# A change to a kernel

A Trainium2 kernel in raw Bass. Each change is traced through the code before it is run; then its result is given, and at the end why.

## The inputs

The reference program's inputs, by name, type and shape:

~~~text
L0_attn_x: float32 [2, 1024, 128]
L0_attn_w_qkv: float32 [384, 128]
L0_attn_w_out: float32 [128, 128]
L0_attn_b_out: float32 [128]
L0_ffn_Wg: float32 [128, 8]
L0_ffn_w1: float32 [128, 512]
L0_ffn_w2: float32 [512, 128]
L1_attn_in_proj_w: float32 [512, 128]
L1_attn_in_proj_b: float32 [512]
L1_attn_conv_w: float32 [256, 1, 4]
L1_attn_conv_b: float32 [256]
L1_attn_x_proj_w: float32 [40, 256]
L1_attn_dt_proj_w: float32 [256, 8]
L1_attn_dt_proj_b: float32 [256]
L1_attn_A_log: float32 [256, 16]
L1_attn_D_param: float32 [256]
L1_attn_out_proj_w: float32 [128, 256]
L1_attn_out_proj_b: float32 [128]
L1_ffn_w_up: float32 [512, 128]
L1_ffn_w_down: float32 [128, 512]
~~~

## The kernel

This version passes the check below. Parts that the changes do not touch are left out, as marked.

~~~python
from contextlib import ExitStack
import concourse.bass as bass
from concourse import mybir
F32 = mybir.dt.float32
BF16 = mybir.dt.bfloat16
ALU = mybir.AluOpType
ACT = mybir.ActivationFunctionType
AX = mybir.AxisListType
P = 128
CH = 512
TPC = CH // P
LN_EPS = 1e-5
# ... lines 13 to 15 left out
def macaron_kernel(nc, x_in, w_qkvT, w_outT, b_out, Wg, w1, w2, in_wT, in_b, conv_w, conv_b,
                   xp_wT, dt_wT, dt_b, A_log, D_param, op_wT, op_b, upT, downT, out):
    B, L, D = x_in.shape
    T = B * L
    NT = T // P
    NC = T // CH
    TPB = L // P
    E = Wg.shape[1]
    DFF = w1.shape[1]
    KB = DFF // P
    H, HD, WIN = 16, 8, 64
# ... lines 27 to 36 left out
    with ExitStack() as ctx:
        def sb(name, shape, dt=F32):
            return ctx.enter_context(nc.sbuf_tensor(name, shape, dt))
        def sem(name):
            return ctx.enter_context(nc.semaphore(name))
        x = sb("x", [P, NT * D])
        wproj = sb("wproj", [P, 4 * P + 2 * DI])
        wqkv, wo, win = wproj[:, 0:3 * P], wproj[:, 3 * P:4 * P], wproj[:, 4 * P:]
# ... lines 45 to 49 left out
        wdn = sb("wdn", [P, KB, P])
# ... lines 51 to 80 left out
        xn, xT = xnT[:, 0:CH], xnT[:, CH:2 * CH]
        rows = sb("rows", [P, NS, L])
        crep, brep = rows[:, 0:12, :], rows[:, 12:16, :]
        shared = rows[:, :, :].rearrange("p n l -> p (n l)")
        def home(at, *dims):
            size = 1
            for d in dims:
                size *= d
            names = "abcd"[:len(dims)]
            flat = shared[:, at:at + size]
            if len(dims) == 1:
# ... lines 92 to 98 stand in the diff
        topd = sb("topd", [P, TPC, 8])
        tope = sb("tope", [P, TPC, 8])
        gz = sb("gz", [P, 8, TPC])
        g12 = sb("g12", [P, TPC, 2])
        gn = sb("gn", [P, TPC, 2])
        gs = sb("gs", [P, TPC])
        asum = sb("asum", [P, 2])
        thr = sb("thr", [P, 4])
        qraw = ssum
        qm = home(8192, HPG, T)
        mask1 = home(4608, P).bitcast(BF16).rearrange("p (f k) -> p f k", f=2)
        smax = sb("smax", [P, H])
        rden = sb("rden", [P, H])
        cx = sb("cx", [P, H, HD])
        cxT = sb("cxT", [P, P])
        xb = home(7680, 2, HV, DC - 1 + CH)
        cacc = [home(9744, HV, CH), home(10768, HV, CH)]
        u = sb("u", [P, HV, T])
        g = sb("g", [P, HV, T])
        s3 = [sb(f"s3{b}", [KS3, L], BF16) for b in range(2)]
        delta = sb("delta", [P, B * HV, L])
        va = home(4736, 2, 2 * TPC, H * (HD + 1)).rearrange("p c w (h e) -> p c w h e", e=HD + 1)
        ssub = g[:, 0, :].rearrange("p (j n) -> p j n", j=JG)
# ... lines 122 to 128 stand in the diff
        hC = [sb(f"hC{i}", [P, L]) for i in range(4)]
        ysb = sb("ysb", [P, L])
        xdbc = [ysb, wmoe]
        c_dram = nc.dram_tensor("c_rows", [B, 2 * NS, L], F32, kind="Internal")
        bk01 = ctx.enter_context(nc.psum_tensor("bk01", [P, 1024], F32))
        bk2345 = ctx.enter_context(nc.psum_tensor("bk2345", [P, 2048], F32))
        bk23, bk45 = bk2345[:, 0:1024], bk2345[:, 1024:2048]
        bank = [bk01[:, 0:512], bk01[:, 512:1024], bk23[:, 0:512], bk23[:, 512:1024]]
        bk67 = ctx.enter_context(nc.psum_tensor("bk67", [P, 1024], F32))
        psT, bank5 = bk45[:, 0:512], bk45[:, 512:1024]
        psG, psQ = bk67[:, 0:512], bk67[:, 512:1024]
        psD = [psQ, bank5]
        w_in = sem("w_in")
        x_inp = [sem(f"x_inp{c}") for c in range(NC)]
        w_gate, w_up, w_down = sem("w_gate"), sem("w_up"), sem("w_down")
        set_pool = sem("set_pool")
        set_attn = sem("set_attn")
        set_ssm = sem("set_ssm")
        set_front = sem("set_front")
        set_pool_step = sem("set_pool_step")
        set_act = sem("set_act")
# ... lines 150 to 155 stand in the diff
                "ln_step": sem(name + "_lnstep"),
                "nscale": sem(name + "_nscale") if ternary else None,
                "root": sem(name + "_root"),
                "xn": sem(name + "_xn"),
                "xpose": sem(name + "_xpose"),
            }
        class Ffn:
            def __init__(self, name, ternary, w_up, w_down, func):
                self.ternary, self.w_up, self.w_down, self.func = ternary, w_up, w_down, func
                self.ln = layer_norm_semaphores(name, ternary)
                self.xn, self.xpose = self.ln["xn"], self.ln["xpose"]
                self.xT = sem(name + "_xT")
                self.up = sem(name + "_up")
                self.h = sem(name + "_h")
                self.gstep = sem(name + "_gstep")
                self.down = sem(name + "_down")
                self.xupd = sem(name + "_xupd")
# ... lines 173 to 178 stand in the diff
                    self.rms = sem(name + "_rms")
                else:
                    self.logit = sem(name + "_logit")
                    self.topd = sem(name + "_topd")
                    self.tope = sem(name + "_tope")
                    self.scale = sem(name + "_scale")
        moe0 = Ffn("moe0", False, w1s, w2s, ACT.Relu)
        moe1 = Ffn("moe1", False, w1s, w2s, ACT.Relu)
        ter0 = Ffn("ter0", True, wup, wdn, ACT.Gelu)
        ter1 = Ffn("ter1", True, wup, wdn, ACT.Gelu)
        at = {k: sem("at_" + k) for k in (
            "full", "free", "qm", "bias", "s", "max", "sub", "p", "pt", "pts", "pv", "rden", "cx", "cxt", "cxs", "op", "xupd")} | layer_norm_semaphores("at")
        m1 = {k: sem("m1_" + k) for k in (
            "xT", "proj", "xb", "tap", "cstep", "conv", "u", "g")} | layer_norm_semaphores("m1")
        m2 = {k: sem("m2_" + k) for k in (
            "xp", "xdbc", "hi", "rest", "mid", "s3", "dt", "delta", "zc", "du0", "du", "B", "dBu", "dBup", "dA", "scan", "hC", "sum", "y", "yg", "op", "xupd", "bias", "hClast")}
        c_out = [sem(f"c_out{b}") for b in range(B)]
# ... lines 196 to 206 left out
            def link(ins):
                count[0] += 1
                ins.then_inc(s, 1)
                eng.wait_ge(s, base + count[0])
            return link
        LN_DVE = {False: 1, True: 4}
        def ln_stats(dve, r, idx, tok0, nt, ternary):
            link = stepper(dve, r["ln_step"], idx * LN_DVE[ternary])
# ... lines 215 to 221 left out
        def ln_apply(dve, r, idx, tok0, nt, ternary):
            dve.wait_ge(r["root"], 2 * idx + 2)
            scale = powers[:, 0:nt]
            if ternary:
                link = stepper(dve, r["ln_step"], idx * LN_DVE[ternary] + 1)
                link(nc.vector.tensor_tensor(rr[:, 0:nt], powers[:, TPC:TPC + nt], powers[:, 0:nt], ALU.mult))
                carry_wait_vector()
                nc.vector.tensor_scalar(rr[:, 0:nt], rr[:, 0:nt], RMS_EPS, None, ALU.add).then_inc(r["ln_step"], 1)
                dve.wait_ge(r["ln_step"], idx * LN_DVE[ternary] + 3)
                nc.vector.reciprocal(sd[:, 0:nt], rr[:, 0:nt]).then_inc(r["ln_step"], 1)
                dve.wait_ge(r["ln_step"], idx * LN_DVE[ternary] + 4)
# ... lines 233 to 241 left out
        def ln_pool(pool, r, idx, nt, ternary):
            pool.wait_ge(r["stats"], idx + 1)
            last = nc.gpsimd.tensor_tensor(veps[:, 0:nt], mv[:, 0:nt, 1], lneps[:, 0:nt], ALU.add)
            n = nt
            if ternary:
                last = nc.gpsimd.tensor_tensor(veps[:, TPC:2 * TPC], mv[:, :, 1], zeros[:, 0:TPC], ALU.add)
# ... lines 248 to 251 left out
        class Norm:
            def __init__(self, r, ternary, ready, before):
                self.r, self.ternary, self.ready, self.before = r, ternary, ready, before
            def first(self, dve, c):
                dve.wait_ge(*self.ready(c))
                ln_stats(dve, self.r, c, c * CH, TPC, self.ternary)
            def second(self, dve, c):
                if c == 0 and self.before:
                    dve.wait_ge(*self.before)
                ln_apply(dve, self.r, c, c * CH, TPC, self.ternary)
            def root(self, pool, c):
                ln_pool(pool, self.r, c, TPC, self.ternary)
        n_moe0 = Norm(moe0.ln, False, lambda c: (x_inp[c], 16), None)
        n_at = Norm(at, False, lambda c: (moe0.xupd, c + 1), (moe0.xpose, NC))
        n_moe1 = Norm(moe1.ln, False, lambda c: (at["xupd"], TPC * (c + 1)), (at["xpose"], NC))
        n_ter0 = Norm(ter0.ln, True, lambda c: (moe1.xupd, c + 1), (moe1.xpose, NC))
        n_m1 = Norm(m1, False, lambda c: (ter0.xupd, c + 1), (ter0.xpose, NC))
        n_ter1 = Norm(ter1.ln, True, lambda c: (m2["xupd"], c + 1), (m1["xpose"], NC))
# ... lines 270 to 294 left out
        def ffn_vector(dve, f, n, following, between=None, begun=False):
            def gate(c):
                link = stepper(dve, f.gstep, c * 8)
                dve.wait_ge(f.logit, c + 1)
                if f is moe0 and c == 2:
# ... lines 300 to 307 left out
                link(nc.vector.tensor_reduce(gz[:, 0, :], tope[:, :, :], AX.X, ALU.add))
# ... lines 309 to 312 left out
                link(nc.vector.tensor_tensor(gz[:, 2, :], g12[:, :, 0], g12[:, :, 1], ALU.add))
# ... lines 314 to 318 left out
                nc.vector.tensor_tensor(gs[:, :], gn[:, :, 0], gn[:, :, 1], ALU.add).then_inc(f.scale, 1)
            def mean_square(c):
                dve.wait_ge(f.ssq, c + 1)
                nc.vector.tensor_scalar(gz[:, 0, :], psG[:, 0:TPC], 1.0 / DFF, None, ALU.mult).then_inc(f.gsum, 1)
            def rms(c):
                link = stepper(dve, f.gstep, c * 2)
                dve.wait_ge(f.rms, c + 1)
                link(nc.vector.tensor_scalar(gz[:, 2, :], gz[:, 1, :], RMS_EPS, 2.0, ALU.add, ALU.mult))
                link(nc.vector.reciprocal(gs[:, :], gz[:, 2, :]))
            def update(c):
                dve.wait_ge(f.down, c + 1)
                if not f.ternary:
                    dve.wait_ge(f.scale, c + 1)
                for i in range(TPC):
                    at_ = c * CH + i * D
                    last = nc.vector.scalar_tensor_tensor(out=xs(at_, D), in0=psD[c % 2][:, i * D:(i + 1) * D],
                                                          scalar=gs[:, i:i + 1], in1=xs(at_, D),
                                                          op0=ALU.mult, op1=ALU.add)
                last.then_inc(f.xupd, 1)
# ... lines 338 to 347 stand in the diff
                else:
                    advance(dve, n, following, c)
                    gate(c)
                update(c)
                if f is moe0 and c == 0:
# ... lines 353 to 359 stand in the diff
            pool.wait_ge(f.sq, 2 * c + 2)
            if c > 0:
                pool.wait_ge(f.ssq, c)
            nc.gpsimd.tensor_tensor(ssum[:, :], hsq[:, 0, :], hsq[:, 2, :], ALU.add).then_inc(f.ssum, 1)
        def ffn_root(pool, f, c):
            pool.wait_ge(f.gsum, c + 1)
            nc.gpsimd.tensor_tensor(gz[:, 1, :], gz[:, 0, :], half[:, 0:TPC], ALU.pow).then_inc(f.rms, 1)
        def transposes(pe, r, xT_s, idx, before=None):
            pe.wait_ge(r["xn"], idx + 1)
            if idx > 0:
# ... lines 370 to 372 left out
            for i in range(TPC):
                last = nc.tensor.transpose(psT[:, i * P:(i + 1) * P], xn[:, i * P:(i + 1) * P], ident[:, :])
            last.then_inc(r["xpose"], 1)
        def logits_of(f, c, i):
            to = bank[0] if f is moe1 and c == 0 else psG
            return to[:, i * 8:(i + 1) * 8]
        def up_block(pe, f, k):
            nc.tensor.matmul(bank[k][:, :], f.w_up[:, k * P:(k + 1) * P], xT[:, :],
                             start=True, stop=True).then_inc(f.up, 1)
        def down_block(pe, f, c, k):
            pe.wait_ge(f.h, c * KB + k + 1)
            for i in range(TPC):
                last = nc.tensor.matmul(psD[c % 2][:, i * P:(i + 1) * P], hT[:, k, i * P:(i + 1) * P],
                                        f.w_down[:, k, :], start=(k == 0 and i == 0), stop=(k == KB - 1),
                                        skip_group_check=True)
            return last
        def ffn_tensor(pe, f, following, psG_free, psD_free, ahead=None, begun=False):
            def up(c):
                pe.wait_ge(f.xT, c + 1)
                if not f.ternary:
# ... lines 393 to 396 left out
                    if f is moe0 and c == 2:
                        pe.wait_ge(set_dve_step, 1)
                        nc.tensor.matmul(psG[:, 64:66], ones[:, :], asum[:, :], start=True, stop=True)
                    if f is moe0 and c == 0:
# ... lines 401 to 404 left out
                    last.then_inc(f.logit, 1)
                if f is moe0 and c == 0:
                    pe.wait_ge(w_up, 16)
                for k in range(KB):
                    up_block(pe, f, k)
            def down(c):
                if c > 1:
                    pe.wait_ge(f.xupd, c - 1)
                elif psD_free:
                    pe.wait_ge(*psD_free(c))
# ... lines 415 to 420 stand in the diff
                last.then_inc(f.down, 1)
            def token_sums(c):
                pe.wait_ge(f.ssum, c + 1)
                if c > 0:
                    pe.wait_ge(f.gsum, c)
                elif psG_free:
                    pe.wait_ge(*psG_free)
                for i in range(TPC):
                    last = nc.tensor.matmul(psG[:, i:i + 1], ssum[:, i * P:(i + 1) * P], ones[:, 0:1],
                                            start=True, stop=True)
                last.then_inc(f.ssq, 1)
            for c in range(int(begun), NC):
                up(c)
                if f.ternary and c > 0:
                    token_sums(c - 1)
                if c + 1 < NC:
                    transposes(pe, f.ln, f.xT, c + 1)
                elif following:
                    following(pe)
# ... lines 440 to 446 stand in the diff
            if used:
                act.wait_ge(*used)
            nc.scalar.copy(xT[:, :], psT).then_inc(xT_s, 1)
        def take_up(act, f, c, k):
            act.wait_ge(f.up, c * KB + k + 1)
            nc.scalar.activation(hT[:, k, :], bank[k][:, :], f.func).then_inc(f.h, 1)
        def ffn_scalar(act, f, following, begun=False):
            if f.ternary:
                nc.scalar.preload_act_table(f.func)
# ... lines 456 to 467 stand in the diff
                    following(act)
                if not f.ternary:
                    act.wait_ge(f.topd, c + 1)
                    nc.scalar.activation(tope[:, :, :], topd[:, :, :], ACT.Exp).then_inc(f.tope, 1)
# ... lines 472 to 478 stand in the diff
            chunk = x[:, c * CH:(c + 1) * CH].rearrange("p (t d) -> p t d", d=D)
# ... lines 480 to 486 stand in the diff
            last.then_inc(at["qm"], 1)
        def attn_vector(dve):
            def soften(t, j):
                s3d = bank[j][:, :].rearrange("p (a k) -> p a k", a=HPG)
                if j == 0:
                    dve.wait_ge(at["s"], t + 1)
                nc.vector.tensor_reduce(smax[:, j * HPG:(j + 1) * HPG], s3d, AX.X, ALU.max).then_inc(at["max"], 1)
                dve.wait_ge(at["max"], t * JG + j + 1)
                m = smax[:, j * HPG:(j + 1) * HPG].rearrange("p (a o) -> p a o", o=1).to_broadcast([P, HPG, P])
                if t > 0:
# ... lines 497 to 499 left out
            def context(t):
                dve.wait_ge(at["pv"], t * JG + JG)
                nc.vector.reciprocal(rden[:, :], psO[:, :, HD]).then_inc(at["rden"], 1)
# ... lines 503 to 505 left out
                nc.vector.tensor_tensor(cx[:, :, :], psO[:, :, 0:HD],
                                        rden[:, :].rearrange("p (h o) -> p h o", o=1).to_broadcast([P, H, HD]),
                                        ALU.mult).then_inc(at["cx"], 1)
            def update(t):
                dve.wait_ge(at["op"], t + 1)
                dve.wait_ge(at["bias"], t // TPC + 1)
                nc.vector.tensor_tensor(xs(t * D, D), psP, xs(t * D, D), ALU.add).then_inc(at["xupd"], 1)
# ... lines 513 to 534 left out
                if t == NT - 1:
                    n_moe1.first(dve, 1)
                    n_moe1.second(dve, 1)
            context(NT - 1)
            update(NT - 1)
        def transpose_first(pe):
            pe.wait_ge(at["xn"], 1)
            pe.wait_ge(moe0.xT, NC)
            for i in range(TPC):
                last = nc.tensor.transpose(psT[:, i * P:(i + 1) * P], xn[:, i * P:(i + 1) * P], ident[:, :])
            last.then_inc(at["xpose"], 1)
# ... lines 546 to 584 stand in the diff
                    pe.wait_ge(at["sub"], t * JG - JG + j + 1)
                first = int(t % TPB == 0)
                nc.tensor.matmul(bank[j][:, :].rearrange("p (a k) -> p a k", a=HPG), identb[:, :],
                                 mask1[:, first:first + 1, :].to_broadcast([P, HPG, P]),
# ... lines 589 to 595 stand in the diff
                    for s in range(2):
                        for j in range(JG):
                            last = nc.tensor.matmul(bank[j][64 * s:64 * s + 64, a * P:(a + 1) * P],
                                                    qm[32 * j:32 * j + 32, a, t * P + 64 * s:t * P + 64 * s + 64],
                                                    kT[32 * j:32 * j + 32, b, r * P + 64 * s:r * P + 64 * s + P],
                                                    start=False, stop=True, skip_group_check=True)
                last.then_inc(at["s"], 1)
            def prob_t(t, j):
                pe.wait_ge(at["p"], t * JG + j + 1)
# ... lines 605 to 611 stand in the diff
                last.then_inc(at["pt"], 1)
# ... lines 613 to 620 stand in the diff
                    h = j * HPG + a
                    for s in range(2):
                        last = nc.tensor.matmul(psO[64 * s:64 * s + 64, h, :],
                                                pT[:, j, a * P + 64 * s:a * P + 64 * s + 64],
                                                va[:, t // TPC % 2, 2 * (t % TPC) + s, h, :], start=True, stop=True)
# ... lines 626 to 632 stand in the diff
            def expert_up(k):
                pe.wait_ge(moe1.xT, 1)
                pe.wait_ge(at["sub"], NT * JG - JG + k + 1)
                up_block(pe, moe1, k)
            def expert_logits():
                pe.wait_ge(moe1.h, 1)
                for i in range(TPC):
                    last = nc.tensor.matmul(logits_of(moe1, 0, i), xT[:, i * P:(i + 1) * P], wg[:, :],
                                            start=True, stop=True)
                last.then_inc(moe1.logit, 1)
            def context_t(t):
                pe.wait_ge(at["cx"], t + 1)
                nc.tensor.transpose(psX, cx[:, :, :].rearrange("p h e -> p (h e)"), ident[:, :]).then_inc(at["cxt"], 1)
            def project(t):
                pe.wait_ge(at["cxs"], t + 1)
                nc.tensor.matmul(psP, cxT[:, :], wo[:, :], start=True, stop=True).then_inc(at["op"], 1)
            pe.wait_ge(set_attn, 1)
            for j in range(JG):
                if j == 3:
# ... lines 652 to 659 stand in the diff
                if ahead and i == 1:
                    transpose_x(c + 1)
# ... lines 662 to 668 stand in the diff
                prob_t(t, 1)
                if t > 0:
                    project(t - 1)
                if t + 1 < NT:
                    mask_scores(t + 1, 0)
                    mask_scores(t + 1, 1)
                if t == NT - 1:
                    expert_up(0)
# ... lines 677 to 684 stand in the diff
                    scores(t + 1)
                if t == NT - 2:
                    expert_transposes()
                if t == NT - 1:
                    expert_up(1)
                values(t, 0)
                values(t, 1)
                prob_t(t, 3)
                if t == NT - 1:
                    expert_up(2)
                values(t, 2)
                values(t, 3)
            expert_up(3)
            expert_logits()
            pe.wait_ge(at["pts"], NT * JG - 1)
            transposes(pe, moe1.ln, moe1.xT, 1)
            down_block(pe, moe1, 0, 0)
            down_block(pe, moe1, 0, 1)
            context_t(NT - 1)
            down_block(pe, moe1, 0, 2)
            project(NT - 1)
# ... lines 706 to 718 stand in the diff
                    last.then_inc(at["free"], 1)
                    return
                if c > 1:
# ... lines 722 to 738 stand in the diff
            def probs_t(t, j):
                act.wait_ge(at["pt"], t * JG + j + 1)
                if t > 0:
                    act.wait_ge(at["pv"], t * JG - JG + j + 1)
                nc.scalar.copy(pT[:, j, :], psPT[j % 2]).then_inc(at["pts"], 1)
            def copy_ctx(t):
                act.wait_ge(at["cxt"], t + 1)
                if t > 0:
                    act.wait_ge(at["op"], t)
                nc.scalar.copy(cxT[:, :], psX).then_inc(at["cxs"], 1)
            take_q(0)
            take_k(0)
            for t in range(NT):
                c, i = t // TPC, t % TPC
                ahead = c + 1 < NC
                if t == NT - 1:
                    act.wait_ge(moe1.xpose, 1)
                    act.wait_ge(moe0.up, NC * KB)
# ... lines 757 to 766 stand in the diff
                    take_x(c + 1)
# ... lines 768 to 774 stand in the diff
                probs_t(t, 1)
                probs(t, 3)
# ... lines 777 to 784 stand in the diff
            take_up(act, moe1, 0, 0)
            take_up(act, moe1, 0, 1)
            probs_t(NT - 1, 3)
            take_up(act, moe1, 0, 2)
            take_up(act, moe1, 0, 3)
            copy_ctx(NT - 1)
        CPB = L // CH
        PROJ = 2 * HV
        xp_of = [bk67, bk01]
        def conv_chunk(dve, c, r, norm=None):
# ... lines 795 to 797 left out
            for k in range(1, DC):
                for h in range(HV):
                    last = nc.vector.scalar_tensor_tensor(out=acc[:, h, :], in0=xb[:, r, h, k:k + CH],
                                                          scalar=cw[:, h, k:k + 1], in1=acc[:, h, :],
                                                          op0=ALU.mult, op1=ALU.add)
# ... lines 803 to 815 left out
        def in_proj(pe, c):
            pe.wait_ge(m1["xT"], c + 1)
            if c == 0:
                pe.wait_ge(ter0.h, NC * KB)
            for k in range(PROJ):
# ... lines 821 to 824 left out
                nc.tensor.matmul(bank[k][:, :], win[:, k * P:(k + 1) * P], xT[:, :],
# ... lines 826 to 842 left out
        def take_conv_in(act, c):
            r = c % CPB
            if r > 0:
                act.wait_ge(m1["xb"], c * HV)
                for h in range(HV):
                    nc.scalar.copy(xb[:, r, h, 0:DC - 1], xb[:, r - 1, h, CH:CH + DC - 1])
            for h in range(HV):
# ... lines 850 to 852 left out
                nc.scalar.activation(xb[:, r, h, DC - 1:], bank[h][:, :], ACT.Identity,
# ... lines 854 to 862 left out
        def take_gate(act, c):
            for h in range(HV):
                act.wait_ge(m1["proj"], c * PROJ + HV + h + 1)
                nc.scalar.activation(g[:, h, bass.ds(c * CH, CH)], bank[HV + h][:, :], ACT.Silu,
# ... lines 867 to 872 left out
        def take_xdbc(act, b):
            act.wait_ge(m2["xp"], b + 1)
            act.wait_ge(set_xdbc, 1)
            nc.scalar.copy(xdbc[b][0:KS3 + RK, :], xp_of[b][0:KS3 + RK, :]).then_inc(m2["xdbc"], 1)
# ... lines 877 to 888 left out
        UNITS = [(b, h) for b in range(B) for h in range(HV)]
# ... lines 890 to 897 left out
        def ssm2_vector(dve):
            def spread_times_du(k):
                if on_pool(k):
                    return
                dve.wait_ge(m2["B"], k + 1 - pooled(k))
# ... lines 903 to 917 left out
            for k in range(STEPS):
# ... lines 919 to 928 left out
                nc.vector.tensor_tensor_scan(hst[k % 3][:, :], dA[k % 2][:, :], dBu[k % 3][:, :], 0.0,
                                             ALU.mult, ALU.add).then_inc(m2["scan"], 1)
# ... lines 931 to 938 left out
            def out_add(c):
# ... lines 940 to 942 left out
                nc.vector.tensor_tensor(xs(c * CH, CH), dA[b][:, r * CH:(r + 1) * CH], xs(c * CH, CH), ALU.add
                                        ).then_inc(m2["xupd"], 1)
# ... lines 945 to 955 left out
        def ssm2_pool(pool):
            def out_bias(b):
                batch = x[:, b * L:(b + 1) * L].rearrange("p (t d) -> p t d", d=D)
                nc.gpsimd.tensor_tensor(batch, batch, bop[:, :].rearrange("p (o d) -> p o d", o=1).to_broadcast([P, TPB, D]),
                                        ALU.add).then_inc(m2["bias"], 1)
# ... lines 961 to 985 left out
            for b in range(B):
# ... lines 987 to 1003 left out
        def ssm2_tensor(pe):
# ... lines 1005 to 1031 left out
            def spread_B(k):
# ... lines 1033 to 1045 left out
                last.then_inc(m2["B"], 1)
# ... lines 1047 to 1051 left out
            def add_state(k):
# ... lines 1053 to 1056 left out
                if k == 0:
                    pe.wait_ge(m2["s3"], B)
# ... lines 1059 to 1100 left out
            transposes(pe, ter1.ln, ter1.xT, 0)
            out_proj(3)
        def ssm2_scalar(act):
            def take_hi(b):
                nc.scalar.copy(s3[b][:, :], xp_of[b][0:KS3, :]).then_inc(m2["hi"], 1)
            def take_mid(b):
                act.wait_ge(m2["rest"], 2 * b + 1)
                nc.scalar.copy(s3[b][0:4 * NS, :], xp_of[b][0:4 * NS, :]).then_inc(m2["mid"], 1)
            def take_lo(b):
                act.wait_ge(m2["rest"], 2 * b + 2)
                nc.scalar.copy(s3[b][0:2 * NS, :], xp_of[b][0:2 * NS, :]).then_inc(m2["s3"], 1)
            def take_z(i):
                act.wait_ge(m2["dt"], i + 1)
                nc.scalar.copy(delta[:, i, :], z_of[i][:, :]).then_inc(m2["zc"], 1)
# ... lines 1115 to 1122 left out
            def take_sum(i):
# ... lines 1124 to 1129 left out
                nc.scalar.copy(ysb[:, :], bk01[:, :]).then_inc(m2["y"], 1)
# ... lines 1131 to 1169 left out
        def magnitudes(dve):
            dve.wait_ge(w_in, 16 * len(loads))
            link = stepper(dve, set_dve_step, 0)
            nc.vector.tensor_reduce(asum[:, 0:1], wup[:, :], AX.X, ALU.add, apply_absolute_value=True)
            link(nc.vector.tensor_reduce(asum[:, 1:2], wdn[:, :, :], AX.XY, ALU.add, apply_absolute_value=True))
# ... lines 1175 to 1191 left out
        loads = [
            (wqkv[:, :], w_qkvT), (wo[:, :], w_outT), (bo[:, :], b_out.rearrange("(o n) -> o n", o=1).to_broadcast([P, P])),
# ... lines 1194 to 1200 left out
        ]
        xpv = xp_wT.rearrange("(h p) n -> p h n", p=P)
        for r in range(3):
            loads.append((wx[:, :, r * 2 * NS:(r + 1) * 2 * NS], xpv[:, :, RK:RK + 2 * NS]))
        loads.append((wx[:, :, KS3:KS3 + RK], xpv[:, :, 0:RK]))
        block = ctx.enter_context(nc.Block())
        @block.sync
        def _(sp):
            for c in range(NC):
                sp.dma_start(x[:, c * CH:(c + 1) * CH].rearrange("p (t d) -> p t d", d=D),
# ... lines 1211 to 1216 stand in the diff
            rows_out(0)
            for q in range(STEPS // 4):
                i = q // 4
                b = UNITS[i][0]
                if q == 0:
                    sp.wait_ge(c_out[0], 16)
                if q == 1:
                    sp.wait_ge(m1["u"], NC)
                if q == 3:
                    rows_out(1)
                if i == HV and q % 4 == 0:
                    sp.wait_ge(c_out[1], 16)
                if q >= 3:
                    sp.wait_ge(m2["hC"], 4 * (q - 3) + 4)
                group = c_dram[b, NS + q % 4 * 4:NS + q % 4 * 4 + 4, :].rearrange("(o n) l -> o n l", o=1)
                sp.dma_start(crep[:, q % 3 * 4:q % 3 * 4 + 4, :], group.to_broadcast([P, 4, L])).then_inc(c_rep[q % 3], 16)
                if i % HV == 0 and q % 2 == 0 and q % 4 < 4:
                    half_ = q % 4 // 2
                    if b > 0:
                        sp.wait_ge(m2["dBup"], pooled((i - 1) * NS + 8 * half_ + 8))
                    group = c_dram[b, 0:NS, :].rearrange("(o n e) l -> o n e l", o=1, e=4)[:, 2 * half_:2 * half_ + 2, 3, :]
                    sp.dma_start(brep[:, 2 * half_:2 * half_ + 2, :], group.to_broadcast([P, 2, L])).then_inc(b_rep[half_], 16)
            for c in range(NC):
                sp.wait_ge(ter1.xupd, c + 1)
                sp.dma_start(x_dst[:, c * TPC:(c + 1) * TPC, :],
                             x[:, c * CH:(c + 1) * CH].rearrange("p (t d) -> p t d", d=D)).then_inc(out_done, 16)
            sp.wait_ge(out_done, 16 * NC)
        @block.gpsimd
        def _(pool):
# ... lines 1246 to 1259 left out
            link(nc.gpsimd.memset(identb[:, :], 0.0))
            select(identb[:, :], ALU.not_equal, 1.0, 0, [[-1, P]], 1)
            link(nc.gpsimd.memset(qmask[:, :], HD ** -0.5))
            for j in range(JG):
                select(qmask[32 * j:32 * j + 32, :], ALU.is_ge, 0.0, 0, [[-HD, HPG]], 1)
            for j in range(JG):
                select(qmask[32 * j:32 * j + 32, :], ALU.is_ge, 0.0, HD - 1, [[HD, HPG]], -1)
            link(nc.gpsimd.memset(mask1[:, :, :], 0.0))
            for s in range(2):
                select(mask1[64 * s:64 * s + 64, :, :], ALU.is_gt, MASKED, 0, [[0, 2], [1, P]], -1)
# ... lines 1270 to 1276 stand in the diff
                n_at.root(pool, c)
            attn_bias(pool, 0)
            link(nc.gpsimd.memset(xdbc[0][:, :], 1.0))
            link(nc.gpsimd.memset(minusb[:, :], 0.0))
            select(minusb[:, :], ALU.not_equal, -1.0, 0, [[-1, 4 * NS]], 1)
            link(nc.gpsimd.memset(sel[:, :, :], 0.0))
            for r in range(2):
                select(sel[:, :, :], ALU.not_equal, 1.0, -2 * NS * r, [[-1, NS], [0, P]], 1)
            nc.gpsimd.affine_select(out=sel[:, :, :], in_=sel[:, :, :], compare_op=ALU.not_equal, fill=1.0,
                                    base=-4 * NS, pattern=[[-1, NS], [0, P]],
# ... lines 1287 to 1300 left out
            for c in range(NC):
                ffn_pool(pool, ter0, c)
                if c + 3 < NC:
                    n_ter0.root(pool, c + 3)
                else:
                    n_m1.root(pool, c + 3 - NC)
                ffn_root(pool, ter0, c)
            n_m1.root(pool, NC - 1)
            pool.wait_ge(w_in, 16 * len(loads))
            pool.wait_ge(m1["xn"], NC)
            ssm2_pool(pool)
# ... lines 1312 to 1318 stand in the diff
        @block.scalar
        def _(act):
            act.dma_start(wg[:, :], Wg).then_inc(w_gate, 16)
            act.dma_start(w1s[:, :], w1).then_inc(w_up, 16)
            act.dma_start(w2s[:, :, :], w2.rearrange("(k p) n -> p k n", p=P)).then_inc(w_down, 16)
            act.preload_act_table(ACT.Exp)
            copy_xT(act, moe0.ln, moe0.xT, 0, None)
            ffn_scalar(act, moe0, take_first)
            attn_scalar(act)
            ffn_scalar(act, moe1, lambda act: copy_xT(act, ter0.ln, ter0.xT, 0, (moe1.up, NC * KB)), begun=True)
            ffn_scalar(act, ter0, lambda act: copy_xT(act, m1, m1["xT"], 0, (ter0.up, NC * KB)))
# ... lines 1330 to 1333 left out
            copy_xT(act, ter1.ln, ter1.xT, 0, (m2["delta"], len(UNITS)))
            ffn_scalar(act, ter1, None)
        @block.vector
        def _(dve):
            dve.wait_ge(set_pool, 1)
            lead(dve, n_moe0)
            ffn_vector(dve, moe0, n_moe0, n_at)
            attn_vector(dve)
            ffn_vector(dve, moe1, n_moe1, n_ter0, begun=True)
            ffn_vector(dve, ter0, n_ter0, n_m1, ssm1_first)
            ssm1_vector(dve)
            ssm2_vector(dve)
            ffn_vector(dve, ter1, n_ter1, None)
        @block.tensor
        def _(pe):
            pe.wait_ge(set_pool, 1)
            for r in range(3):
                nc.tensor.matmul(bank[r % 4][:, :].rearrange("p (a k) -> p a k", a=TPC), ident[:, :],
                                 ident[:, :].rearrange("p (o k) -> p o k", o=1).to_broadcast([P, TPC, P]),
                                 start=True, stop=True)
            transposes(pe, moe0.ln, moe0.xT, 0)
            ffn_tensor(pe, moe0, transpose_first, None, None)
            attn_tensor(pe)
            ffn_tensor(pe, moe1, lambda pe: transposes(pe, ter0.ln, ter0.xT, 0, (moe1.xT, NC)), (at["xupd"], NT), None,
                       begun=True)
            pe.wait_ge(set_dve_step, 8)
            ffn_tensor(pe, ter0, lambda pe: transposes(pe, m1, m1["xT"], 0, (ter0.xT, NC)), (moe1.topd, NC),
                       lambda c: (moe1.xupd, c + 3), lambda pe: in_proj(pe, 0))
# ... lines 1362 to 1365 left out
            ffn_tensor(pe, ter1, None, (m2["xupd"], NC), lambda c: (m2["xupd"], NC))
# ... lines 1367 to 1397 left out
~~~

## The check

Each version is built for the chip and then run in the instruction-level simulator with its race detector on. The run must end, and the outputs must be finite and agree with the reference within bounds. A version can fail by a data race, a semaphore race, a deadlock, NaN or inf, wrong values, a read of memory that it has not written, or a refusal by the build. The simulator fills memory that was never written with NaN and refuses most reads of bytes that still belong to an earlier tile.

## Change 1, to the kernel above

~~~diff
--- before.py
+++ after.py
@@ -92,7 +92,7 @@
                 return flat
             return flat.rearrange(f"p ({' '.join(names)}) -> p {' '.join(names)}", **dict(zip(names, dims)))
         hT = home(0, KB, CH)
-        hsq = home(2048, KB, CH)
+        hsq2 = [home(2048, KB, CH), home(4608, KB, CH)]
         aw = home(4096, DFF)
         ssum = home(7104, CH)
         top = sb("top", [P, TPC, 8])
@@ -122,7 +122,7 @@
         pT = g[:, 1, :].rearrange("p (j n) -> p j n", j=JG)
         spare = delta[:, :, :].rearrange("p i l -> p (i l)")
         kT = spare[:, 0:B * (64 + L)].rearrange("p (b n) -> p b n", b=B)
-        xw = spare[:, 2304:2304 + 2 * (64 + CH)].rearrange("p (c n) -> p c n", c=2)
+        xw = spare[:, 2304:2304 + 2 * CH].rearrange("p (c n) -> p c n", c=2)
         du = [sb(f"du{i}", [P, L]) for i in range(2)]
         dBu = [sb(f"dBu{i}", [P, L]) for i in range(3)]
         hst = [sb(f"hst{i}", [P, L]) for i in range(3)]
@@ -150,6 +150,7 @@
         set_dve = sem("set_dve")
         set_dve_step = sem("set_dve_step")
         out_done = sem("out_done")
+        v_shift = [sem(f"v_shift{q}") for q in range(2)]
         def layer_norm_semaphores(name, ternary=False):
             return {
                 "stats": sem(name + "_stats"),
@@ -173,6 +174,7 @@
                 if ternary:
                     self.hsq = sem(name + "_hsq")
                     self.sq = sem(name + "_sq")
+                    self.last = sem(name + "_last")
                     self.ssum = sem(name + "_ssum")
                     self.ssq = sem(name + "_ssq")
                     self.gsum = sem(name + "_gsum")
@@ -338,10 +340,15 @@
             for c in range(NC):
                 if f.ternary:
                     advance_two(dve, n, following, c)
+                    if f is ter1 and c == NC - 2:
+                        last_pair(dve, f, 0)
                     mean_square(c)
                     if between and c == NC - 1:
                         between(dve)
                     rms(c)
+                    if f is ter1 and c == NC - 2:
+                        last_pair(dve, f, 2)
+                        last_total(dve, f)
                 elif begun and c == 0:
                     n.first(dve, 2)
                     gate(c)
@@ -353,7 +360,17 @@
                     magnitudes(dve)
                 if f is moe0 and c == 2:
                     ternary_weights(dve, 0)
+        def last_pair(dve, f, k):
+            hsq = hsq2[(NC - 1) % 2]
+            dve.wait_ge(f.hsq, (NC - 1) * KB + k + 2)
+            nc.vector.tensor_tensor(hsq[:, k, :], hsq[:, k, :], hsq[:, k + 1, :], ALU.add).then_inc(f.last, 1)
+        def last_total(dve, f):
+            hsq = hsq2[(NC - 1) % 2]
+            dve.wait_ge(f.last, 2)
+            dve.wait_ge(f.ssq, NC - 1)
+            nc.vector.tensor_tensor(ssum[:, :], hsq[:, 0, :], hsq[:, 2, :], ALU.add).then_inc(f.ssum, 1)
         def ffn_pool(pool, f, c):
+            hsq = hsq2[c % 2]
             for k in range(0, KB, 2):
                 pool.wait_ge(f.hsq, c * KB + k + 2)
                 nc.gpsimd.tensor_tensor(hsq[:, k, :], hsq[:, k, :], hsq[:, k + 1, :], ALU.add).then_inc(f.sq, 1)
@@ -415,6 +432,8 @@
                 if f is moe0 and c == 0:
                     pe.wait_ge(w_down, 16)
                 for k in range(KB):
+                    if f is ter1 and c == NC - 1 and k == KB - 1:
+                        token_sums(c)
                     last = down_block(pe, f, c, k)
                     if f is moe0 and c == NC - 1 and k == 1:
                         attn_first(pe)
@@ -440,7 +459,7 @@
                 down(c)
             if ahead:
                 ahead(pe)
-            if f.ternary:
+            if f is ter0:
                 token_sums(NC - 1)
         def copy_xT(act, r, xT_s, idx, used):
             act.wait_ge(r["xpose"], idx + 1)
@@ -456,12 +475,11 @@
             for c in range(NC):
                 for k in range(0 if c > 0 or not begun else KB, KB):
                     take_up(act, f, c, k)
-                if f.ternary:
-                    if c > 0:
-                        act.wait_ge(f.ssum, c)
-                    for k in range(KB):
+                    if f.ternary:
+                        if c > 1:
+                            act.wait_ge(f.ssum, c - 1)
                         act.wait_ge(f.h, c * KB + k + 1)
-                        nc.scalar.activation(hsq[:, k, :], hT[:, k, :], ACT.Square).then_inc(f.hsq, 1)
+                        nc.scalar.activation(hsq2[c % 2][:, k, :], hT[:, k, :], ACT.Square).then_inc(f.hsq, 1)
                 if c + 1 < NC:
                     copy_xT(act, f.ln, f.xT, c + 1, (f.up, (c + 1) * KB))
                 elif following:
@@ -472,7 +490,15 @@
         psO = bk67[:, 0:H * (HD + 1)].rearrange("p (h e) -> p h e", e=HD + 1)
         psP, psX = bk67[:, 160:160 + P], bk67[:, 288:288 + P]
         psPT = [psT, bank5]
-        psV = [psQ, bank5]
+        def shifted(c):
+            return 16 * (2 + c % 2) * (c // 2 + 1)
+        def shift_values(sp, c):
+            b = c % 2
+            sp.wait_ge(at["free"], 4 * c + 4)
+            sp.dma_start(va[64:128, b, 0:2 * TPC:2, :, :], va[0:64, b, 1:2 * TPC:2, :, :]).then_inc(v_shift[b], 16)
+            sp.dma_start(va[0:64, b, 2:2 * TPC:2, :, :], va[64:128, b, 1:2 * TPC - 1:2, :, :]).then_inc(v_shift[b], 16)
+            if b == 1:
+                sp.dma_start(va[0:64, b, 0:1, :, :], va[64:128, 0, 2 * TPC - 1:2 * TPC, :, :]).then_inc(v_shift[b], 16)
         def attn_bias(pool, c):
             pool.wait_ge(w_in, 16 * len(loads))
             pool.wait_ge(at["xn"], c + 1)
@@ -480,7 +506,7 @@
             nc.gpsimd.tensor_tensor(chunk, chunk, bo[:, :].rearrange("p (o d) -> p o d", o=1).to_broadcast([P, TPC, D]),
                                     ALU.add).then_inc(at["bias"], 1)
         def attn_queries(pool, c):
-            pool.wait_ge(at["free"], 5 * c + 2)
+            pool.wait_ge(at["free"], 4 * c + 2)
             for a in range(HPG):
                 last = nc.gpsimd.tensor_tensor(qm[:, a, c * CH:(c + 1) * CH], qraw[:, :],
                                                qmask[:, a:a + 1].to_broadcast([P, CH]), ALU.mult)
@@ -546,39 +572,35 @@
         def take_first(act):
             act.wait_ge(set_attn, 1)
             act.wait_ge(at["xpose"], 1)
-            nc.scalar.copy(xw[:, 0, 64:64 + CH], psT).then_inc(at["free"], 1)
+            nc.scalar.copy(xw[:, 0, :], psT).then_inc(at["free"], 1)
         def attn_first(pe):
             pe.wait_ge(w_in, 16 * len(loads))
             pe.wait_ge(moe0.xupd, NC - 1)
             pe.wait_ge(at["free"], 1)
-            nc.tensor.matmul(psQ, wqkv[:, 0:P], xw[:, 0, 64:64 + CH], start=True, stop=True).then_inc(at["full"], 1)
+            nc.tensor.matmul(psQ, wqkv[:, 0:P], xw[:, 0, :], start=True, stop=True).then_inc(at["full"], 1)
             pe.wait_ge(moe0.h, NC * KB)
-            nc.tensor.matmul(bank[3][:, :], wqkv[:, P:2 * P], xw[:, 0, 64:64 + CH], start=True, stop=True
+            nc.tensor.matmul(bank[3][:, :], wqkv[:, P:2 * P], xw[:, 0, :], start=True, stop=True
                              ).then_inc(at["full"], 1)
         def attn_tensor(pe):
             def transpose_x(c):
                 pe.wait_ge(at["xn"], c + 1)
-                pe.wait_ge(at["free"], 5 * c)
+                pe.wait_ge(at["free"], 4 * c)
                 for i in range(TPC):
                     last = nc.tensor.transpose(psQ[:, i * P:(i + 1) * P], xn[:, i * P:(i + 1) * P], ident[:, :])
                 last.then_inc(at["xpose"], 1)
             def project_q(c):
-                pe.wait_ge(at["free"], 5 * c + 1)
-                nc.tensor.matmul(psQ, wqkv[:, 0:P], xw[:, c % 2, 64:64 + CH], start=True, stop=True
+                pe.wait_ge(at["free"], 4 * c + 1)
+                nc.tensor.matmul(psQ, wqkv[:, 0:P], xw[:, c % 2, :], start=True, stop=True
                                  ).then_inc(at["full"], 1)
             def project_k(c):
-                pe.wait_ge(at["free"], 5 * c + 2)
-                nc.tensor.matmul(psQ, wqkv[:, P:2 * P], xw[:, c % 2, 64:64 + CH], start=True, stop=True
+                pe.wait_ge(at["free"], 4 * c + 2)
+                nc.tensor.matmul(psQ, wqkv[:, P:2 * P], xw[:, c % 2, :], start=True, stop=True
                                  ).then_inc(at["full"], 1)
-            def project_v(c, p):
-                if c == 0 and p == 1:
-                    pe.wait_ge(moe0.xupd, NC)
-                else:
-                    pe.wait_ge(at["free"], 5 * c + 3 + p)
+            def project_v(c):
+                pe.wait_ge(at["free"], 4 * c + 3)
                 for n in range(4):
-                    at_ = (4 * p + n) * 64
-                    last = nc.tensor.matmul(psV[int(c == 0 and p == 1)][:, n * P:(n + 1) * P], xw[:, c % 2, at_:at_ + P], wqkv[:, 2 * P:3 * P],
-                                            start=True, stop=True)
+                    last = nc.tensor.matmul(psQ[:, n * P:(n + 1) * P], xw[:, c % 2, n * P:(n + 1) * P],
+                                            wqkv[:, 2 * P:3 * P], start=True, stop=True)
                 last.then_inc(at["full"], 1)
             def mask_scores(t, j):
                 if t > 0:
@@ -589,7 +611,7 @@
                                  start=True, stop=False, skip_group_check=True)
             def scores(t):
                 c, b, r = t // TPC, t // TPB, t % TPB
-                pe.wait_ge(at["free"], 5 * c + 3)
+                pe.wait_ge(at["free"], 4 * c + 3)
                 if c > 0:
                     pe.wait_ge(at["qm"], c)
                 for a in range(HPG):
@@ -605,7 +627,7 @@
                 if t * JG + j >= 2:
                     pe.wait_ge(at["pts"], t * JG + j - 1)
                 elif j == 1:
-                    pe.wait_ge(at["free"], 5)
+                    pe.wait_ge(moe0.xupd, NC)
                 for a in range(HPG):
                     last = nc.tensor.transpose(psPT[j % 2][:, a * P:(a + 1) * P], ssub[:, j, a * P:(a + 1) * P],
                                                ident[:, :])
@@ -613,8 +635,9 @@
             def values(t, j):
                 pe.wait_ge(at["pts"], t * JG + j + 1)
                 if j == 0:
-                    c, i = t // TPC, t % TPC
-                    pe.wait_ge(at["free"], 5 * c + 4 + i // 2)
+                    c = t // TPC
+                    pe.wait_ge(at["free"], 4 * c + 4)
+                    pe.wait_ge(v_shift[c % 2], shifted(c))
                     if t > 0:
                         pe.wait_ge(at["xupd"], t)
                 for a in range(HPG):
@@ -626,7 +649,7 @@
                 last.then_inc(at["pv"], 1)
             def expert_transposes():
                 pe.wait_ge(moe1.xn, 1)
-                pe.wait_ge(at["free"], 5 * NC)
+                pe.wait_ge(at["free"], 4 * NC)
                 for i in range(TPC):
                     last = nc.tensor.transpose(psQ[:, i * P:(i + 1) * P], xn[:, i * P:(i + 1) * P], ident[:, :])
                 last.then_inc(moe1.xpose, 1)
@@ -652,8 +675,7 @@
                     pe.wait_ge(at["free"], 3)
                 mask_scores(0, j)
             scores(0)
-            project_v(0, 0)
-            project_v(0, 1)
+            project_v(0)
             for t in range(NT):
                 c, i = t // TPC, t % TPC
                 ahead = c + 1 < NC
@@ -662,7 +684,7 @@
                 if ahead and i == 2:
                     project_k(c + 1)
                 if ahead and i == 3:
-                    project_v(c + 1, 1)
+                    project_v(c + 1)
                 prob_t(t, 0)
                 if t > 0:
                     context_t(t - 1)
@@ -677,8 +699,6 @@
                 prob_t(t, 2)
                 if ahead and i == 1:
                     project_q(c + 1)
-                if ahead and i == 2:
-                    project_v(c + 1, 0)
                 if t + 1 < NT:
                     mask_scores(t + 1, 2)
                     mask_scores(t + 1, 3)
@@ -706,13 +726,10 @@
             down_block(pe, moe1, 0, 3).then_inc(moe1.down, 1)
         def attn_scalar(act):
             def take_x(c):
-                if c % (NC // B) > 0:
-                    act.wait_ge(at["free"], 5 * c - 4)
-                    nc.scalar.copy(xw[:, c % 2, 0:64], xw[:, 1 - c % 2, CH:CH + 64])
                 act.wait_ge(at["xpose"], c + 1)
-                nc.scalar.copy(xw[:, c % 2, 64:64 + CH], psQ).then_inc(at["free"], 1)
+                nc.scalar.copy(xw[:, c % 2, :], psQ).then_inc(at["free"], 1)
             def take_q(c):
-                act.wait_ge(at["full"], 4 * c + 1)
+                act.wait_ge(at["full"], 3 * c + 1)
                 if c == 0:
                     for a in range(HPG):
                         last = nc.scalar.activation(qm[:, a, 0:CH], psQ, ACT.Copy, scale=qmask[:, a:a + 1])
@@ -722,17 +739,17 @@
                     act.wait_ge(at["qm"], c - 1)
                 nc.scalar.copy(qraw[:, :], psQ).then_inc(at["free"], 1)
             def take_k(c):
-                act.wait_ge(at["full"], 4 * c + 2)
+                act.wait_ge(at["full"], 3 * c + 2)
                 b, r = c // (NC // B), c % (NC // B)
                 nc.scalar.copy(kT[:, b, 64 + r * CH:64 + (r + 1) * CH], psQ if c > 0 else bank[3][:, :]
                                ).then_inc(at["free"], 1)
-            def take_v(c, p):
-                act.wait_ge(at["full"], 4 * c + 3 + p)
+            def take_v(c):
+                act.wait_ge(at["full"], 3 * c + 3)
                 if c >= 2:
                     act.wait_ge(at["pv"], (c - 1) * TPC * JG)
-                nc.scalar.copy(va[:, c % 2, 4 * p:4 * p + 4, :, 0:HD],
-                               psV[int(c == 0 and p == 1)].rearrange("p (w h e) -> p w h e", w=4, e=HD)
-                               ).then_inc(at["free"], 1)
+                    act.wait_ge(v_shift[(c - 1) % 2], shifted(c - 1))
+                nc.scalar.copy(va[:, c % 2, 1:2 * TPC:2, :, 0:HD],
+                               psQ.rearrange("p (w h e) -> p w h e", w=4, e=HD)).then_inc(at["free"], 1)
             def probs(t, j):
                 act.wait_ge(at["sub"], t * JG + j + 1)
                 nc.scalar.activation(ssub[:, j, :], ssub[:, j, :], ACT.Exp).then_inc(at["p"], 1)
@@ -757,10 +774,9 @@
                     nc.scalar.copy(xT[:, :], psQ).then_inc(moe1.xT, 1)
                 if t > 0:
                     probs_t(t - 1, 3)
+                if t == 0:
+                    take_v(0)
                 probs(t, 0)
-                if t == 0:
-                    take_v(0, 0)
-                    take_v(0, 1)
                 probs(t, 1)
                 probs_t(t, 0)
                 if ahead and i == 1:
@@ -768,7 +784,7 @@
                 if ahead and i == 2:
                     take_k(c + 1)
                 if ahead and i == 3:
-                    take_v(c + 1, 1)
+                    take_v(c + 1)
                 if t > 0:
                     copy_ctx(t - 1)
                 probs(t, 2)
@@ -777,8 +793,6 @@
                 probs_t(t, 2)
                 if ahead and i == 1:
                     take_q(c + 1)
-                if ahead and i == 2:
-                    take_v(c + 1, 0)
                 if t == 0:
                     act.wait_ge(w_in, 16 * len(loads))
                     nc.scalar.activation(aneg[:, :], alog[:, :], ACT.Exp).then_inc(set_act, 1)
@@ -1211,6 +1225,8 @@
                              x_src[:, c * TPC:(c + 1) * TPC, :]).then_inc(x_inp[c], 16)
             for dst, src in loads:
                 sp.dma_start(dst, src).then_inc(w_in, 16)
+            for c in range(NC):
+                shift_values(sp, c)
             def rows_out(b):
                 sp.wait_ge(m2["xdbc"], b + 1)
                 sp.dma_start(c_dram[b], xdbc[b][4 * NS:6 * NS, :]).then_inc(c_out[b], 16)
@@ -1270,7 +1286,6 @@
             for s in range(2):
                 select(mask1[64 * s:64 * s + 64, :, :], ALU.is_ge, MASKED, 64, [[0, 2], [-1, P]], 1)
             link(nc.gpsimd.memset(mask1[0:64, 1, 0:64], MASKED))
-            link(nc.gpsimd.memset(xw[:, :, 0:64], 0.0))
             link(nc.gpsimd.memset(kT[:, :, 0:64], 0.0))
             nc.gpsimd.memset(va[:, :, :, :, :], 1.0).then_inc(set_attn, 1)
             for c in range(2):
@@ -1312,7 +1327,8 @@
             for c in range(3):
                 n_ter1.root(pool, c)
             for c in range(NC):
-                ffn_pool(pool, ter1, c)
+                if c < NC - 1:
+                    ffn_pool(pool, ter1, c)
                 if c + 3 < NC:
                     n_ter1.root(pool, c + 3)
                 ffn_root(pool, ter1, c)
~~~

### Trace

1. The diff in order.
- `hsq` becomes `hsq2 = [home(2048..), home(4608..)]`; `xw` shrinks to two runs of CH.
- New semaphores are `v_shift[0..1]` and, per ternary Ffn, `last`.
- ter1's last chunk sums its squares on the vector engine (`last_pair`, `last_total`); `ffn_pool` picks `hsq2[c % 2]`; the pool skips ter1's chunk NC-1.
- ter1's last `token_sums` moves inside `down`; ter0 keeps it after the loop.
- Squares interleave with `take_up` and wait one chunk later.
- V is projected once per chunk into odd windows of `va`; `shift_values` fills even windows by DMA on the sync queue. `free` goes 5 to 4 per chunk, `full` 4 to 3, `psV` goes, and `take_v(0)` moves ahead of `probs(0, 0)`.
- The memset of `xw[:, :, 0:64]` goes.

2. Sizes: psum `bk01` [P, 1024] copied to `ysb` [P, L] gives L = 1024. Two `va` halves, two `kT` batches and `c % (NC // B)` fit B = 2, T = 2048, NC = 4, TPC = 4, JG = 4, KB = 4. `xw` ends at 2304 + 1024 = 3328, inside `spare` of 4096; `kT` ends at 2176. No SBUF growth comes from `hsq2`, which is a view of `rows`.

3. Do the windows hold the right tokens? Window w = 2i+s takes keys from r*P + 64*s in the 64-padded `kT`, so it covers chunk tokens 64w-64 to 64w+64. Odd w = 2i+1 is tokens 128i to 128i+128, which is exactly `xw[:, c % 2, n * P:(n + 1) * P]` into `1:2 * TPC:2`. Even w = 2i needs its upper half from window 2i+1's lower half: the first DMA, windows 0,2,4,6 from 1,3,5,7. Its lower half comes from window 2i-1's upper half: the second DMA, 2,4,6 from 1,3,5. Window 0 of an odd chunk takes window 7 of half 0: the third DMA. Shapes match (4, 3 and 1 windows), and the last two dims carry the ones column along.

4. Window 0, lower half, of even chunks (t = 0 and 8) is written by nobody except `memset(va, 1.0)`; formerly it held zeros. `mask1[:, 1]` for `t % TPB == 0` puts MASKED on partitions 0:64, columns 0:64, which are those keys. Their probability has to vanish already, since the ones column fed the denominator before the change. Finite times zero: values hold.

5. Are `free` and `full` consistent? `take_first` gives free 1, `take_q(0)` 2, `take_k(0)` 3, `take_v(0)` 4. For c = 1: x at t = 1 gives 5, q 6, k at t = 2 gives 7, v at t = 3 gives 8. Waits 4c+1, 4c+2, 4c+3, 4c+4 and 16 for `expert_transposes` agree. `full`: q 3c+1, k 3c+2, v 3c+3 agree.

6. psQ and bank5. `project_v(0)` waits free 3, past the read in `take_q(0)`. `transpose_x(1)` waits free 4. Bank5 held moe0's chunk 3; `prob_t(0, 1)` now waits `moe0.xupd, NC`, which covers its read by `update(3)`. `take_x(c)` overwrites `xw[c % 2]`; its last reader is `project_v(c-2)`, and the scalar queue already waited on that `full` in `take_v(c-2)`. The dropped halo copy takes its own wait with it.

7. `v_shift` races. `shifted` gives 32, 48, 64, 96, matching two DMAs per even chunk and three per odd chunk, so each wait needs every increment issued so far. Can chunk 2's DMAs fill the wait for 32? They need free 12, from `take_v(2)`, which waits pv 16, after `values` of tiles 0 to 3 passed 32. Chunk 3 needs `take_v(3)`, with pv 32, after tiles 4 to 7 passed 48; the scalar queue passed 48 in `take_v(2)`.

8. Reuse of `va`. `take_v(2)` overwrites half 0's odd windows; readers are chunk 0's two DMAs, tiles 0 to 3, which waited for those DMAs (pv 16), and chunk 1's third DMA (`v_shift[1]` 48). `take_v(3)` overwrites half 1; pv 32 covers tiles 4 to 7, which waited for chunk 1's DMAs. Even windows are written after free 4c+4, behind the same pv waits. The three DMAs of one chunk touch disjoint bytes: reads in odd windows, writes in even ones. The DMA page of the Trainium skill says that only the full increment means the data landed; the waits are for full sums.

9. Does the sync queue block anything? Every load is issued before `shift_values`, and what follows waits for m2. At t = 0, `take_v(0)` needs only `project_v(0)`, which is issued before `prob_t(0, 0)`. `take_v(2)` at t = 7 needs chunk 1's shift, released at t = 3. No cycle.

10. `hsq2[1]` spans 4608 to 6656, over `mask1` (4608 to 4736) and `va` (to 7040), not `aw` (4096 to 4608) or `ssum` (7104). ter0's squares follow ter0's `up` on the tensor queue, which comes after every `values` and its `v_shift` wait. The region is also `crep` slot 1 (rows 4 to 7). The DMA at q = 1 waits `m1["u"], NC`; its chunk 3 projection is issued after ter0's last `token_sums`, which waited on the pool's last sum. At ter1, `up` comes after `out_proj(3)`; the internals of `out_proj` are left out, but `hT` at slot 0 already needs the same finished scan.

11. Squares wait `ssum >= c - 1` for c > 1: chunk 2 waits 1, chunk 3 waits 2, meaning chunks 0 and 1 were summed. That is the previous owner of `hsq2[c % 2]`. Overwriting `hT` is safe against the reads of `down(c-1)` because `up(c)` follows it in the tensor queue.

12. ter1's vector part at c = 2: `last_pair(0)` waits hsq 14, squares (3,0) and (3,1). Can that deadlock ahead of `mean_square(2)`? Those need `up(3)`, which the tensor queue issues before `token_sums(2)`; as `mean_square(2)` needs `token_sums(2)`, the norm of chunk 3 must already precede it on the vector queue. `advance_two`'s body is left out, yet it is the only call between. `down(2)`, in front of `up(3)`, waits xupd 1, from `update(0)`. `rms(2)` needs the pool's `ffn_root(2)`, after `ffn_pool(2)` with ssq 2. `last_pair(2)` waits hsq 16; the scalar queue needs only ssum 2. All clear.

13. `ssum` now has two incrementers. `token_sums(2)` waits 3; the vector increment comes after `ssq, NC - 1`, which `token_sums(2)` posts. So 3 is met by the pool alone, and the buffer is free for the overwrite. `f.last, 2` covers the vector engine's own read-after-write.

14. `token_sums(3)` within `down(3)`: ssum 4 comes before `update(2)` in the vector queue, gsum 3 from `mean_square(2)`, and `down(3)` waits xupd 2. It writes psG (bank 6) while the accumulation stands in bank5, so its start flag clears nothing of that group. `mean_square(3)` waits ssq 4. The pool's last `ffn_root` needs gsum 4 only.

15. Removing one `link` shifts the pool step count; the stepper counts itself. Any fixed wait on `set_pool_step` is in left-out lines.

16. Every suspicion closes on a printed line. The riskiest new access is `take_v(2)` over window 7 that chunk 1's third DMA reads; `act.wait_ge(v_shift[(c - 1) % 2], shifted(c - 1))` closes it. The forecast is that the version passes.

Verdict before the run: it passes the check (chance of passing: 88 in 100).

### Result

The version passed the check. It also gave the right result on a Trainium2 chip.

## Why change 1 passed

A near version failed with a semaphore race:

~~~text
SemaphoreRace: DVE (I-3473) increments semaphore 180:ter1_sq from 6 to 7 and is not ordered after Pool (I-739)'s wait for it >= 6, which can be met by Pool (I-735) (incremented it to 5), Pool (I-737) (incremented it to 6) and also by Pool (I-735) (incremented it to 5) and this update: on hardware the wait may pass after either.
~~~

From that version to this one:

~~~diff
--- before.py
+++ after.py
@@ -175,4 +175,5 @@
                     self.hsq = sem(name + "_hsq")
                     self.sq = sem(name + "_sq")
+                    self.last = sem(name + "_last")
                     self.ssum = sem(name + "_ssum")
                     self.ssq = sem(name + "_ssq")
@@ -363,8 +364,8 @@
             hsq = hsq2[(NC - 1) % 2]
             dve.wait_ge(f.hsq, (NC - 1) * KB + k + 2)
-            nc.vector.tensor_tensor(hsq[:, k, :], hsq[:, k, :], hsq[:, k + 1, :], ALU.add).then_inc(f.sq, 1)
+            nc.vector.tensor_tensor(hsq[:, k, :], hsq[:, k, :], hsq[:, k + 1, :], ALU.add).then_inc(f.last, 1)
         def last_total(dve, f):
             hsq = hsq2[(NC - 1) % 2]
-            dve.wait_ge(f.sq, 2 * NC)
+            dve.wait_ge(f.last, 2)
             dve.wait_ge(f.ssq, NC - 1)
             nc.vector.tensor_tensor(ssum[:, :], hsq[:, 0, :], hsq[:, 2, :], ALU.add).then_inc(f.ssum, 1)
~~~

The easiest place to break is the handover of ter1's last chunk from Pool to the vector engine. `last_pair(dve, f, 0)` waits only for `f.hsq` 14, and the scalar engine's squares of chunk 3 wait only for `f.h` and for `ssum` 2. Nothing there waits for Pool's pair sums of chunk 2, whose end Pool awaits by `pool.wait_ge(f.sq, 2 * c + 2)`, that is 6.

The line that keeps it right is `.then_inc(f.last, 1)`, with `dve.wait_ge(f.last, 2)`: only Pool now raises `f.sq`.

In the near version `last_pair` raised `f.sq`. The message shows Pool (I-735) bringing it to 5. Then either Pool (I-737) or the vector engine's I-3473 could make it 6, so Pool might add `hsq[:, 0, :]` and `hsq[:, 2, :]` before chunk 2's second pair sum had finished. The check fails a version for a semaphore race, and the message gives the rule: a wait must not be open to being met by different increments. Wrong values on a chip from the near version: not run.

`f.ssum` also gained a second incrementer, but `dve.wait_ge(f.ssq, NC - 1)` holds that one until `token_sums(2)`, which waits for 3, is done.

The trace in hindsight. The forecast was right. Step 16 overstates: not every suspicion closed on a printed line, as steps 10, 12 and 15 themselves say. Step 13 comes nearest to deciding it. It clears the two incrementers of `ssum` with `f.ssq` 3, and the recount agrees. For `f.last` it gives only the vector engine's read-after-write. It does not say that sharing `f.sq` would let Pool's wait for 6 pass early, so the risk shown by the near version was closed only in passing. The shift counts of steps 7 and 8 recount to 32, 48, 64 and 96.

Step 4 (the mask's value), step 10 (later projections and `out_proj`), step 12 (`advance_two`) and step 15 rested on left-out lines. The pass settles them for the simulator, and the chip run gave the right result.

To carry over. When part of a loop's last trip moves to another engine, check each semaphore it raises against the old engine's waits: if the new engine can run ahead, its increment can meet an earlier wait, so it needs its own semaphore or a wait that orders it.
